# A change to a kernel

A Trainium2 kernel in raw Bass. Each change is traced through the code before it is run; then its result is given, and at the end why.

## The inputs

From the reference program:

~~~python
kernel_name = 'mk_decoder_postln_d1_seqx_r8_675d49'
~~~

The reference program's inputs, by name, type and shape:

~~~text
x: float32 [4, 256, 256]
itok_BxS_13_99985: int32 [4, 256]
ctx_2048: float32 [4, 256, 256]
L0_attn_q_proj: float32 [256, 256]
L0_attn_k_proj: float32 [256, 256]
L0_attn_v_proj: float32 [256, 256]
L0_attn_o_proj: float32 [256, 256]
L0_ffn_Wr: float32 [256, 4]
L0_ffn_br: float32 [4]
L0_ffn_Wg: float32 [4, 256, 1024]
L0_ffn_Wu: float32 [4, 256, 1024]
L0_ffn_Wd: float32 [4, 1024, 256]
~~~

## The kernel

This version passes the check below. Parts that the changes do not touch are left out, as marked.

~~~python
from contextlib import ExitStack
import numpy as np
import concourse.bass as bass
import concourse.mybir as mybir
F32, F16, BF16, I32 = mybir.dt.float32, mybir.dt.float16, mybir.dt.bfloat16, mybir.dt.int32
ALU, ACT, AX = mybir.AluOpType, mybir.ActivationFunctionType, mybir.AxisListType
P = 128
B, S, D = 4, 256, 256
H, DK = 16, 16
E, F = 4, 1024
T = B * S
NT = T // P
TB = S // P
NK = D // P
NF = F // P
NS = NT + E - 1
G = 4
# ... lines 18 to 21 left out
SLOT = 64
ROW = D + 2
VOCAB_PART = 12500 // E
W_SCALE = 256.0
EPS = 1e-5
# ... lines 27 to 34 stand in the diff
NR3 = (E - 1) * T + NS * P
CH = 1024
NCTX = E * NK * D // CH
EW = 2 * NK * F + NF * D
NCH = NCTX + E * EW // CH
RING = 4
# ... lines 41 to 46 stand in the diff
    with ctx:
        def sb(name, shape, dt):
            return ctx.enter_context(nc.sbuf_tensor(name, shape, dt))
        def sem(name):
            return ctx.enter_context(nc.semaphore(name))
        wf_hi = sb("wf_hi", [P, E * EW], F16)
# ... lines 53 to 58 left out
        identF = sb("identF", [P, P], F32)
        identH = sb("identH", [P, P], F16)
        identB = sb("identB", [P, P], BF16)
        before = sb("before", [P, P], F16)
        ones = sb("ones", [P, P], F16)
        maskS = sb("maskS", [P, G, P], BF16)
# ... lines 65 to 81 stand in the diff
        base_e = sb("base_e", [P, E], F32)
        where = sb("where", [P, NS, E], F32)
        pos = sb("pos", [P, NS], F32)
        pos_i = sb("pos_i", [P, NS], I32)
        tile_ge = sb("tile_ge", [P, NS, E - 1], F32)
        tile_e = sb("tile_e", [P, NS], F32)
        tile_i = sb("tile_i", [P, 2, NS], I32)
        wr_sb = sb("wr_sb", [P, NK, E], F32)
        br_sb = sb("br_sb", [P, E], F32)
        lg = sb("lg", [P, NS, E], F32)
        ex = sb("ex", [P, NS, E], F32)
        ohf = sb("ohf", [P, NS, E], F32)
        top = sb("top", [P, NS], F32)
        valid = sb("valid", [P, NS], F32)
        off = sb("off", [P, NS], F32)
# ... lines 97 to 107 left out
        def carve(shape, dt):
            n = int(np.prod(shape))
            size = n * (4 if dt in (F32, I32) else 2)
            a = arena[:, at[0] // 4:(at[0] + size) // 4]
            at[0] += size
            assert at[0] <= ARENA, at[0]
            if dt != F32:
                a = a.bitcast(dt)
            names = "abcd"[:len(shape)]
            return a.rearrange(f"p ({' '.join(names)}) -> p {' '.join(names)}", **dict(zip(names, shape)))
# ... lines 118 to 141 left out
        XS = carve([NS, ROW], F32)
        X2 = carve([NS, ROW], F32)
        a_hi = [carve([NK, P], F16) for _ in range(2)]
        a_lo = [carve([NK, P], F16) for _ in range(2)]
        sg = carve([F], F32)
        hh = carve([F], F32)
# ... lines 148 to 154 stand in the diff
        ps = ctx.enter_context(nc.psum_tensor("ps", [P, 8, 512], F32))
        def ps16(k, rows=slice(0, P)):
            return ps[rows, k, :].bitcast(F16)
        sorted2 = nc.dram_tensor("sorted2", [NS * P, ROW], F32, kind="Internal").ap()
        sorted3 = nc.dram_tensor("sorted3", [NR3, ROW], F32, kind="Internal").ap()
        in_ids, in_wo, in_xtok, in_r = (sem(n) for n in ("in_ids", "in_wo", "in_xtok", "in_r"))
        in_wqkv = [sem(f"in_wqkv{k}") for k in range(NK)]
        in_xT = [sem(f"in_xT{b}") for b in range(B)]
        in_ch = [sem(f"in_ch{r}") for r in range(RING)]
        in_late = [sem(f"in_late{r}") for r in range(LATE)]
        const_z, const_r, const_s, const_m, const_q2, fillrow = (sem(n) for n in (
            "const_z", "const_r", "const_s", "const_m", "const_q2", "fillrow"))
        filled = sem("filled")
        w_hi, w_lo, x_hi, x_lo, c_hi, c_lo = (sem(n) for n in ("w_hi", "w_lo", "x_hi", "x_lo", "c_hi", "c_lo"))
        proj_qk, proj_v, qkv_hi, qkv_lo = (sem(n) for n in ("proj_qk", "proj_v", "qkv_hi", "qkv_lo"))
        kT_rdy, qT_rdy, kT_done, q_even, q_odd = (sem(n) for n in ("kT_rdy", "qT_rdy", "kT_done", "q_even", "q_odd"))
        s_rdy, maxed, m_neg, mT_rdy, mT_done, m_row = (sem(n) for n in (
            "s_rdy", "maxed", "m_neg", "mT_rdy", "mT_done", "m_row"))
        st_rdy, exped, p_lo, av_rdy, o_read, o_norm = (sem(n) for n in (
            "st_rdy", "exped", "p_lo", "av_rdy", "o_read", "o_norm"))
# ... lines 175 to 194 stand in the diff
            return (1, 7, 4, 6)[tt] if tt < 2 * TB else 7
        bank_kT, bank_qT = bank_qk, bank_v
        def bank_mT(b):
# ... lines 198 to 207 left out
        def chunk_src(c):
            return ring[:, (c % RING) * CH:(c % RING + 1) * CH]
        xT_st = ring[:, 0:NK * T].rearrange("p (k t) -> p k t", k=NK)
        wqkv_st = ring[:, NK * T:NK * (T + 3 * D)].rearrange("p (k n) -> p k n", k=NK)
        wo_st = ring[:, NK * (T + 3 * D):NK * (T + 4 * D)].rearrange("p (k n) -> p k n", k=NK)
        xTv_hi = xT_hi[:, :].rearrange("p (k t) -> p k t", k=NK)
# ... lines 214 to 221 stand in the diff
            r = n % RING
            return ring[:, r * CH:(r + 1) * CH], in_ch[r], 16 * (n // RING + 1)
        block = ctx.enter_context(nc.Block())
        @block.sync
        def _(sp):
            sp.dma_start(ids_sb[:, :], ids).then_inc(in_ids, 16)
            sp.dma_start(xT_st[:, :, 0:S], xT[:, :, 0:S]).then_inc(in_xT[0], 16)
            for k in range(NK):
                sp.dma_start(wqkv_st[:, k], wqkvT[:, k]).then_inc(in_wqkv[k], 16)
            for b in range(1, B):
                sp.dma_start(xT_st[:, :, b * S:(b + 1) * S], xT[:, :, b * S:(b + 1) * S]).then_inc(in_xT[b], 16)
            sp.dma_start(wo_st, woT).then_inc(in_wo, 16)
# ... lines 234 to 240 left out
            def load(n):
# ... lines 242 to 253 left out
                dst, arrived, _ = staged(n)
                sp.dma_start(dst, src).then_inc(arrived, 16)
            def max_rows(b):
                sp.wait_ge(mT_done, b + 1)
                for par in range(2):
                    row = par * SLOT + 3 * DK
# ... lines 260 to 273 left out
            sp.wait_ge(scat2, 16 * NT)
            for i in range(NS):
                sp.dma_start(XS[:, i, :], sorted2[i * P:(i + 1) * P, :]).then_inc(ld2[i], 16)
            while n < NCH:
                load(n)
                n += 1
            sp.wait_ge(row_rdy, 1)
            for i in range(NS):
# ... lines 282 to 288 stand in the diff
            links = [0]
            def link(ins):
                links[0] += 1
                ins.then_inc(link_g, 1)
                pool.wait_ge(link_g, links[0])
            g.iota(tiles[:, :], pattern=[[1, NS]], base=0, channel_multiplier=0,
# ... lines 295 to 301 stand in the diff
            g.memset(reset_e[:, :, :], 1.0)
            g.memset(ones[:, :].bitcast(F32), float(np.array([0x3C003C00], np.uint32).view(np.float32)[0]))
            g.memset(identH[:, :].bitcast(F32), 0.0)
# ... lines 305 to 310 stand in the diff
                g.memset(Qs[j][:, :, 3, :], 0.0)
                g.memset(Ks[j][:, :, 3, :], 0.0)
            link(g.affine_select(out=identH[:, :], in_=identH[:, :], compare_op=ALU.not_equal, fill=1.0,
                                 base=0, pattern=[[-1, P]], channel_multiplier=1))
# ... lines 315 to 320 left out
            g.affine_select(out=identB[:, :], in_=identB[:, :], compare_op=ALU.not_equal, fill=1.0,
                            base=0, pattern=[[-1, P]], channel_multiplier=1)
            g.affine_select(out=maskS[:, :, :], in_=maskS[:, :, :], compare_op=ALU.is_ge, fill=NEG,
                            base=0, pattern=[[0, G], [-1, P]], channel_multiplier=1).then_inc(const_m, 1)
            g.memset(identF[:, :], 0.0)
            link(g.memset(maskT[:, :, :].bitcast(F32), 0.0))
            g.affine_select(out=identF[:, :], in_=identF[:, :], compare_op=ALU.not_equal, fill=1.0,
                            base=0, pattern=[[-1, P]], channel_multiplier=1)
            g.affine_select(out=maskT[:, :, :], in_=maskT[:, :, :], compare_op=ALU.is_ge, fill=NEG,
                            base=0, pattern=[[0, G], [1, P]], channel_multiplier=-1).then_inc(const_m, 1)
# ... lines 331 to 343 left out
            def scatter2(b):
                for j in range(TB):
                    tt = TB * b + j
                    pool.wait_ge(x1_rdy, tt + 1)
                    g.indirect_dma_start(sorted2[:, :], bass.IndirectOffsetOnAxis(ap=pos_i[:, tt:tt + 1], axis=0),
                                         X1[:, tt, :], None, bounds_check=NS * P - 1,
                                         oob_is_err=False).then_inc(scat2, 16)
            for n in range(STEPS):
# ... lines 352 to 359 left out
                g.tensor_tensor(Pl[n % 2][:, c], Pf[:, c], Ph[n % 2][:, c], ALU.subtract).then_inc(p_lo, 1)
                if n >= 3 * NG + 1 and n - 3 * NG - 1 < B - 2:
                    if n == 3 * NG + 1:
                        pool.wait_ge(filled, 32)
                        pool.wait_ge(pos_rdy, 1)
                    scatter2(n - 3 * NG - 1)
            pool.wait_ge(mv1, NT - TB)
            inv_std(mv[:, :, 1], TB, rs1)
            scatter2(B - 2)
            pool.wait_ge(mv1, NT)
# ... lines 370 to 386 stand in the diff
                pool.wait_ge(ve3, i + 1)
                g.tensor_tensor(rstd[:, p:p + 1], veps[:, p:p + 1], minus_half[:, 0:1], ALU.pow).then_inc(rs3, 1)
                pool.wait_ge(f3, i + 1)
                g.indirect_dma_start(out, bass.IndirectOffsetOnAxis(ap=out_i[:, p:p + 1], axis=0),
                                     fin[p], None, bounds_check=T - 1,
                                     oob_is_err=False).then_inc(scat_out[p], 16)
# ... lines 393 to 397 left out
        def _(act):
# ... lines 399 to 483 left out
            def exps_router(part):
                first, last = PARTS[part]
# ... lines 486 to 490 left out
            for s in range(NS + 6):
# ... lines 492 to 501 left out
                if 0 <= i < NS:
# ... lines 503 to 505 left out
                    a.activation(sg[:, 0:D], ps[:, 2, 0:D], ACT.Silu, scale=1 / W_SCALE).then_inc(sg2, 1)
                i = s - 2
                if 0 <= i < NS:
# ... lines 509 to 511 left out
                    a.activation(h_hi[:, 0:NK], ps[:, 3, 0:D].rearrange("p (k t) -> p k t", k=NK),
                                 ACT.Copy).then_inc(h2hi, 1)
                i = s - 5
                if 0 <= i < NS:
                    act.wait_ge(x2T_rdy, i + 1)
                    if i >= 1:
# ... lines 518 to 531 stand in the diff
                    act.wait_ge(gu_b, i - 1)
                a.activation(a_hi[p], ps[:, 6, 0:D].rearrange("p (k t) -> p k t", k=NK), ACT.Copy).then_inc(a3hi, 1)
            def silu(i, half):
                act.wait_ge((gu_a, gu_b)[half], i + 1)
                if not (isinstance(i, int) and i < 1):
                    act.wait_ge(h3, 2 * i + half - 1)
                a.activation(sg[:, half * 512:(half + 1) * 512], ps[:, 2 * half, :], ACT.Silu,
                             scale=1 / W_SCALE).then_inc(sg3, 1)
            def h_hi3(i):
                act.wait_ge(h3T, i + 1)
                if not (isinstance(i, int) and i < 1):
                    act.wait_ge(y3, i)
# ... lines 544 to 551 stand in the diff
                if not last:
                    x_hi3(i + 1, 1 - p)
                silu(i, 1)
# ... lines 555 to 561 stand in the diff
            tile(NS - 1, (NS - 1) % 2, last=True)
            act.wait_ge(y3, NS - 1)
            for c in range(2):
                act.wait_ge(endT, c + 1)
                a.activation(h_hi[:, 4 * c:4 * c + 4], ps[:, 4 + c, :].rearrange("p (k t) -> p k t", t=P),
                             ACT.Copy).then_inc(end_hi, 1)
        @block.vector
        def _(dve):
            v = nc.vector
            links = [0]
            def link(ins):
                links[0] += 1
                ins.then_inc(link_v, 1)
                dve.wait_ge(link_v, links[0])
            def split_lo(n):
                dve.wait_ge(c_hi, n + 1)
# ... lines 578 to 585 stand in the diff
                link(v.tensor_tensor(tile_ge[:, :, :], tiles[:, :].unsqueeze(2).to_broadcast([P, NS, E - 1]),
                                     end_e[:, 0:E - 1].unsqueeze(1).to_broadcast([P, NS, E - 1]), ALU.is_ge))
                link(v.reduce_sum(tile_e[:, :], tile_ge[:, :, :], AX.X))
                v.tensor_copy(tile_i[:, which, :], tile_e[:, :]).then_inc(tile_rdy, 1)
            def running():
                link(v.tensor_tensor_scan(run[:, :, :].rearrange("p e i -> p (e i)"),
                                          reset[:, :, :].rearrange("p e i -> p (e i)"),
                                          cnt[:, :, :].rearrange("p e i -> p (e i)"), 0.0, ALU.mult, ALU.add))
            def counts():
                dve.wait_ge(cnt_rdy, 1)
                v.tensor_copy(cum[:, 0:NT, :], ps[:, 7, 0:NT * E].rearrange("p (i e) -> p i e", e=E))
                v.tensor_copy(cnt[:, :, 0:NT], ps[:, 7, 256:256 + NT * E].rearrange("p (i e) -> p e i", e=E)
                              ).then_inc(cnt_sb, 1)
            def slots():
                link(v.tensor_tensor(base_e[:, :], end_e[:, :], nt_e[:, :], ALU.subtract))
                link(v.tensor_tensor(run[:, :, 0:NT], run[:, :, 0:NT], cnt[:, :, 0:NT], ALU.subtract))
                link(v.scalar_tensor_tensor(out=run[:, :, 0:NT], in0=base_e[:, :].unsqueeze(2).to_broadcast([P, E, NT]),
                                            scalar=float(P), in1=run[:, :, 0:NT], op0=ALU.mult, op1=ALU.add))
                link(v.tensor_tensor(where[:, 0:NT, :], cum[:, 0:NT, :],
                                     run[:, :, 0:NT].rearrange("p e i -> p i e"), ALU.add))
# ... lines 606 to 658 stand in the diff
                                     jump[:, 0:E - 1].unsqueeze(1).to_broadcast([P, NS, E - 1]), ALU.mult))
                link(v.reduce_sum(tile_row[:, :], tile_ge[:, :, :], AX.X))
                v.tensor_tensor(row_i[:, :], tile_row[:, :], steps[:, :], ALU.add).then_inc(row_rdy, 1)
# ... lines 662 to 667 left out
            v.tensor_tensor(oh[:, 0:NT, :].rearrange("p i e -> p e i"), ge[:, 0:E, :], ge[:, 1:E + 1, :],
                            ALU.subtract).then_inc(oh_rdy, 1)
# ... lines 670 to 705 left out
            def maxima(b, g):
                n = NG * b + g
                dst = Mx[:, :, :, 2 * g:2 * g + 2].rearrange("p t r a -> p t a r")
# ... lines 709 to 730 left out
            def outputs(b, g):
# ... lines 732 to 742 left out
                dst = On[:, :, g * G * DK:(g + 1) * G * DK]
                for q in range(TB):
                    ins = v.tensor_tensor(dst[:, q].rearrange("p (a c) -> p a c", c=DK), Oa[:, q * G:(q + 1) * G, :],
# ... lines 746 to 800 left out
            for step in range(STEPS):
# ... lines 802 to 825 left out
                if 1 <= step < STEPS - 1 and n < ATT_CHUNKS:
                    split_lo(n)
                    n += 1
                if projected_at(step) is not None:
                    proj_lo(projected_at(step))
# ... lines 831 to 837 stand in the diff
            stats1(B - 2)
            norm1(B - 2)
            o_lo(B - 1)
            split_lo(n)
# ... lines 842 to 844 left out
            norm1(B - 1)
            while n < NCH - LAST:
                split_lo(n)
# ... lines 848 to 860 stand in the diff
                                    a_hi[s % 2], ALU.subtract).then_inc(a2lo, 1)
                j = s - 3
                if 0 <= j < NS:
# ... lines 864 to 866 left out
                    v.scalar_tensor_tensor(out=res[j % 2], in0=ps[:, (4, 7)[j % 2], 0:D], scalar=inv,
                                           in1=XS[:, j, 0:D], op0=ALU.mult, op1=ALU.add).then_inc(r2, 1)
# ... lines 869 to 879 left out
                if 0 <= i < NS:
                    dve.wait_ge(h2hi, i + 1)
                    v.tensor_tensor(h_lo[:, 0:NK], ps[:, 3, 0:D].rearrange("p (k t) -> p k t", k=NK),
                                    h_hi[:, 0:NK], ALU.subtract).then_inc(h2lo, 1)
                if 0 <= j < NS:
                    dve.wait_ge(bn2, j + 1)
                    v.bn_aggr(mv[:, j % 2, :], st[:, j % 2, :]).then_inc(mv2, 1)
                i = s - 4
                if 0 <= i < NS:
# ... lines 889 to 904 stand in the diff
                                a_hi[p], ALU.subtract).then_inc(a3lo, 1)
            def gated(i, half):
                dve.wait_ge(sg3, 2 * i + half + 1)
                if not (isinstance(i, int) and i < 1):
                    dve.wait_ge(h3T, i)
                v.scalar_tensor_tensor(out=hh[:, half * 512:(half + 1) * 512], in0=ps[:, 2 * half + 1, :], scalar=inv,
                                       in1=sg[:, half * 512:(half + 1) * 512],
                                       op0=ALU.mult, op1=ALU.mult).then_inc(h3, 1)
            def h_lo3(i):
                dve.wait_ge(h3hi, i + 1)
                v.tensor_tensor(h_lo, ps[:, 4:6, :].rearrange("p c (k t) -> p (c k) t", t=P), h_hi,
                                ALU.subtract).then_inc(h3lo, 1)
            def statistics(i, p, scattered):
                row = XS[:, bass.ds(i, 1), :].rearrange("p o d -> p (o d)")
                dve.wait_ge(y3, i + 1)
                if scattered is not None:
                    dve.wait_ge(scat_out[p], 16 * scattered)
                v.scalar_tensor_tensor(out=res[p], in0=ps[:, 7, 0:D], scalar=row[:, D + 1:D + 2],
                                       in1=row[:, 0:D], op0=ALU.mult, op1=ALU.add).then_inc(r3, 1)
                dve.wait_ge(r3, i + 1)
                v.bn_stats(st[:, p, :], res[p]).then_inc(bn3, 1)
                dve.wait_ge(bn3, i + 1)
                v.tensor_copy(out_i[:, p:p + 1], row[:, D:D + 1])
                v.bn_aggr(mv[:, p, :], st[:, p, :]).then_inc(mv3, 1)
            def finish(i, p):
                dve.wait_ge(rs3, i + 1)
# ... lines 931 to 950 stand in the diff
            tile(NS - 1, 0, last=True, scattered=(NS - 2) // 2)
            for c in range(2):
                dve.wait_ge(end_hi, c + 1)
                v.tensor_tensor(h_lo[:, 4 * c:4 * c + 4], ps[:, 4 + c, :].rearrange("p (k t) -> p k t", t=P),
                                h_hi[:, 4 * c:4 * c + 4], ALU.subtract).then_inc(end_lo, 1)
# ... lines 956 to 959 left out
        def _(pe):
            t = nc.tensor
            def count(bank, first, last):
                n = (last - first) * E
# ... lines 964 to 969 stand in the diff
                        last = t.matmul(dst, xs(k), ws(k), start=(k == 0 and m == 0), stop=(k == nk - 1 and m == 2))
                return last
            def keep_warm(n, moving, bank=6):
                for _ in range(n):
                    t.matmul(ps[:, bank, 0:moving.shape[-1]], ones[:, :], moving, start=True, stop=True)
            pe.wait_ge(const_r, 1)
            pe.wait_ge(oh_rdy, 1)
# ... lines 977 to 1060 left out
            def values(b, g):
# ... lines 1062 to 1070 left out
                for i in range(G):
                    h = G * g + i
                    for qt, parts in ((0, ((0, 0),)), (1, ((1, 0), (2, 1)))):
                        dst = ps[:, 6, (qt * G + i) * w:(qt * G + i + 1) * w]
# ... lines 1075 to 1156 left out
            experts = [pe.value_load(tile_i[0:1, 0, i:i + 1], min_val=0, max_val=E - 1) for i in range(NS)]
# ... lines 1158 to 1160 left out
            for s in range(NS + 7):
# ... lines 1162 to 1169 left out
                if 0 <= i < NS:
                    if i == 0:
                        pe.wait_ge(c_lo, CTX_AT + NCTX)
                    expert = experts[i]
# ... lines 1174 to 1188 left out
                if 0 <= i < NS:
                    expert = experts[i]
# ... lines 1191 to 1205 left out
                if 0 <= i < NS:
                    if i == 0:
                        pe.wait_ge(in_r, 32)
# ... lines 1209 to 1237 stand in the diff
                    at_ = lambda k, n=n: expert * EW + (n * NK + k) * F + half * 512
                    last = three(ps[:, 2 * half + n, :], lambda k: a_hi[p][:, k], lambda k: a_lo[p][:, k],
                                 lambda k: wf_hi[:, bass.ds(at_(k), 512)],
                                 lambda k: wf_lo[:, bass.ds(at_(k), 512)], NK)
# ... lines 1242 to 1248 stand in the diff
                                       identF[:, :])
# ... lines 1250 to 1290 stand in the diff
                last = t.transpose(ps[:, 4 + k // 4, (k % 4) * P:(k % 4 + 1) * P], hh[:, k * P:(k + 1) * P],
                                   identF[:, :])
                if k % 4 == 3:
                    last.then_inc(endT, 1)
            pe.wait_ge(a3lo, NS)
            keep_warm(WARM_END, wf_hi[:, 0:512])
            pe.wait_ge(mv3, NS - 1)
# ... lines 1298 to 1304 left out
def kernel(x, itok_BxS_13_99985, ctx_2048, L0_attn_q_proj, L0_attn_k_proj, L0_attn_v_proj, L0_attn_o_proj,
# ... lines 1306 to 1315 left out
    wf = [np.concatenate([chunked(np.asarray(w)[e]).reshape(P, -1) for w in (L0_ffn_Wg, L0_ffn_Wu, L0_ffn_Wd)],
                         axis=1) for e in range(E)]
# ... lines 1318 to 1336 left out
~~~

## The check

Each version is built for the chip and then run in the instruction-level simulator with its race detector on. The run must end, and the outputs must be finite and agree with the reference within bounds. A version can fail by a data race, a semaphore race, a deadlock, NaN or inf, wrong values, a read of memory that it has not written, or a refusal by the build. The simulator fills memory that was never written with NaN and refuses most reads of bytes that still belong to an earlier tile. The race detector takes semaphore waits and drains, with what follows from them, as order. Queue order serves between TensorE's matmuls and transposes, except in the row-tile case below; on another engine it does not order a compute instruction's write after an earlier compute instruction's read, whatever the distance. It also counts as data races, when nothing orders them, two engines on one PSUM bank and 32-partition quadrant, reads included; two matmuls from different row tiles of one tiling mode into one bank and quadrant; and two Pool instructions in which different Q7 cores both read or both write the same 16 partitions, the cores being counted from each operand's start partition. A wait on an engine's compute instruction covers its earlier compute instructions. Most reads of SBUF or PSUM bytes last written under another tensor's name are refused, padding included.

## Change 1, to the kernel above

~~~diff
--- before.py
+++ after.py
@@ -27,8 +27,9 @@
 NEG = -3.0e38
 PAD_TOKEN = 4096.0
 NOWHERE = 8192.0
-PARTS = ((0, 7), (7, NS))
-PART_BANK = (6, 1)
+PARTS = ((0, 4), (4, 8), (8, 10), (10, NS))
+PART_BANK = (6, 1, 6, 1)
+WIDE = max(b - a for a, b in PARTS) + 1
 PEEL = 4
 LOOPS = (NS - 1 - PEEL) // 2
 assert PEEL + 2 * LOOPS + 1 == NS
@@ -41,6 +42,8 @@
 LATE = 7
 LAST = 5
 WARM_START, WARM_GAP, WARM_END = 30, 8, 5
+WARM_SCATTER, WARM_LOAD = 10, 6
+SCATTER_LAG = PARTS[0][1] + 3
 DOWN = 2 * NK * F
 def build(nc, x_tok, xT, ids, wqkvT, woT, ctxT, Wr, br, Wf, out):
     ctx = ExitStack()
@@ -65,17 +68,18 @@
         maskT = sb("maskT", [P, G, P], BF16)
         fill = sb("fill", [P, ROW], F32)
         steps = sb("steps", [P, NS], F32)
-        region = sb("region", [P, E], F32)
         tiles = sb("tiles", [P, NS], F32)
-        reset = sb("reset", [P, E, NS], F32)
+        reset = sb("reset", [P, E, NT], F32)
         reset_e = sb("reset_e", [P, NS, E], F32)
-        cum = sb("cum", [P, NS, E], F32)
+        region_h = sb("region_h", [P, WIDE, E], F16)
+        oh_sum = sb("oh_sum", [P, len(PARTS), E], F16)
+        cum = sb("cum", [P, NT, E], F32)
         minus_half = sb("minus_half", [P, NS], F32)
         ids_sb = sb("ids_sb", [P, NT], I32)
         ge = sb("ge", [P, E + 1, NT], F32)
         oh = sb("oh", [P, NS, E], F16)
-        cnt = sb("cnt", [P, E, NS], F32)
-        run = sb("run", [P, E, NS], F32)
+        cnt = sb("cnt", [P, E, NT], F32)
+        run = sb("run", [P, E, NT], F32)
         over = sb("over", [P, E, NT], F32)
         nt_e = sb("nt_e", [P, E], F32)
         end_e = sb("end_e", [P, E], F32)
@@ -148,7 +152,6 @@
         h_hi = carve([NF, P], F16)
         h_lo = carve([NF, P], F16)
         x2T = carve([NK, P], F32)
-        xrow = carve([D], F32)
         res = [carve([D], F32) for _ in range(2)]
         fin = [carve([D], F32) for _ in range(2)]
         late = [carve([CH], F32) for _ in range(LATE)]
@@ -175,20 +178,21 @@
         oT_rdy, oT_hi, oT_lo, wo_rdy, res1, bn1, mv1, rs1, x1_rdy = (sem(n) for n in (
             "oT_rdy", "oT_hi", "oT_lo", "wo_rdy", "res1", "bn1", "mv1", "rs1", "x1_rdy"))
         link_v, link_g = sem("link_v"), sem("link_g")
-        oh_rdy, cnt_rdy, cnt_sb, pos_rdy, tile_rdy = (sem(n) for n in ("oh_rdy", "cnt_rdy", "cnt_sb", "pos_rdy", "tile_rdy"))
+        oh_rdy, sum_rdy, cnt_rdy, cnt_sb, pos_rdy, tile_rdy = (sem(n) for n in (
+            "oh_rdy", "sum_rdy", "cnt_rdy", "cnt_sb", "pos_rdy", "tile_rdy"))
         scat2, scat3 = sem("scat2"), sem("scat3")
         scat_out = [sem(f"scat_out{i}") for i in range(2)]
         ld2 = [sem(f"ld2_{i}") for i in range(NS)]
-        ld3 = [sem(f"ld3_{i}") for i in range(PEEL + 2)]
+        ld3 = [sem(f"ld3_{i}") for i in range(NS)]
         a2T, a2hi, a2lo, z_rdy, sg2, h2, h2T, h2hi, h2lo, y2, r2, bn2, mv2, rs2, x2_rdy, x2T_rdy, x2T_sb, lg_rdy = (
             sem(n) for n in ("a2T", "a2hi", "a2lo", "z_rdy", "sg2", "h2", "h2T", "h2hi", "h2lo", "y2", "r2", "bn2", "mv2",
                              "rs2", "x2_rdy", "x2T_rdy", "x2T_sb", "lg_rdy"))
-        lg_sb, ex_rdy, w_rdy, row_rdy = (sem(n) for n in ("lg_sb", "ex_rdy", "w_rdy", "row_rdy"))
+        lg_sb, ex_rdy, w_rdy, row_rdy, valid_rdy = (sem(n) for n in ("lg_sb", "ex_rdy", "w_rdy", "row_rdy", "valid_rdy"))
         p_lo_last = sem("p_lo_last")
         endT, end_hi, end_lo = sem("endT"), sem("end_hi"), sem("end_lo")
-        a3T, a3hi, a3lo, gu_a, gu_b, sg3, h3, h3T, h3hi, h3lo, y3, r3, bn3, mv3, ve3, xrow_rdy, rs3, f3 = (
+        a3T, a3hi, a3lo, gu_a, gu_b, sg3, h3, h3T, h3hi, h3lo, y3, r3, bn3, mv3, ve3, rs3, f3 = (
             sem(n) for n in ("a3T", "a3hi", "a3lo", "gu_a", "gu_b", "sg3", "h3", "h3T", "h3hi", "h3lo", "y3",
-                             "r3", "bn3", "mv3", "ve3", "xrow_rdy", "rs3", "f3"))
+                             "r3", "bn3", "mv3", "ve3", "rs3", "f3"))
         def bank_qk(tt):
             return (0, 2, 3, 5)[tt] if tt < 2 * TB else 0
         def bank_v(tt):
@@ -214,8 +218,14 @@
         xTv_lo = xT_lo[:, :].rearrange("p (k t) -> p k t", k=NK)
         ATT_CHUNKS = NCH - LATE - RING
         CTX_AT = 8
-        ORDER = list(range(NCTX, NCH))
-        ORDER = ORDER[:CTX_AT] + list(range(NCTX)) + ORDER[CTX_AT:]
+        per = EW // CH
+        gate_up_of = [[NCTX + e * per + c for c in range(DOWN // CH)] for e in range(E)]
+        down_of = [[NCTX + e * per + c for c in range(DOWN // CH, per)] for e in range(E)]
+        ORDER = (gate_up_of[0] + gate_up_of[1] + list(range(NCTX)) + gate_up_of[2] + down_of[0] + gate_up_of[3] +
+                 down_of[1] + down_of[2] + down_of[3])
+        assert ORDER.index(NCTX - 1) == CTX_AT + NCTX - 1
+        assert min(ORDER.index(c) for c in gate_up_of[3] + down_of[3]) >= ATT_CHUNKS
+        assert all(ORDER.index(c) < NCH - LAST for e in range(E) for c in gate_up_of[e])
         def staged(n):
             if n >= NCH - LATE:
                 return late[n - (NCH - LATE)], in_late[n - (NCH - LATE)], 16
@@ -282,7 +292,7 @@
                 row = sp.value_load(row_i[0:1, i:i + 1], min_val=0, max_val=NR3 - P)
                 if i == 0:
                     sp.wait_ge(scat3, 16 * NS)
-                sp.dma_start(XS[:, i, :], sorted3[bass.ds(row, P), :]).then_inc(ld3[min(i, PEEL + 1)], 16)
+                sp.dma_start(XS[:, i, :], sorted3[bass.ds(row, P), :]).then_inc(ld3[i], 16)
         @block.gpsimd
         def _(pool):
             g = nc.gpsimd
@@ -295,7 +305,7 @@
                    allow_small_or_imprecise_dtypes=True)
             g.iota(steps[:, :], pattern=[[P, NS]], base=0, channel_multiplier=0,
                    allow_small_or_imprecise_dtypes=True)
-            g.iota(region[:, :], pattern=[[T, E]], base=0, channel_multiplier=0,
+            g.iota(region_h[:, :, :], pattern=[[0, WIDE], [T // P, E]], base=0, channel_multiplier=0,
                    allow_small_or_imprecise_dtypes=True)
             g.memset(cnt[:, :, :], 0.0)
             g.memset(reset[:, :, :], 1.0)
@@ -305,6 +315,7 @@
             link(g.memset(before[:, :].bitcast(F32), 0.0))
             g.memset(reset[:, :, 0:1], 0.0)
             g.memset(reset_e[:, :, 0:1], 0.0)
+            g.memset(region_h[:, WIDE - 1, :], 0.0)
             g.affine_select(out=before[:, :], in_=before[:, :], compare_op=ALU.is_ge, fill=1.0,
                             base=0, pattern=[[-1, P]], channel_multiplier=1).then_inc(const_r, 1)
             for j in range(2):
@@ -370,17 +381,28 @@
             inv_std(mv[:, :, 1], TB, rs1)
             scatter2(B - 1)
             for i in range(NS):
+                pool.wait_ge(ld2[i], 16)
+            g.tensor_scalar(valid[:, :], XS[:, :, D], float(T), None, ALU.is_lt).then_inc(valid_rdy, 1)
+            g.tensor_copy(X2[:, :, D:D + 1], XS[:, :, D:D + 1]).then_inc(valid_rdy, 1)
+            pool.wait_ge(valid_rdy, 1)
+            g.tensor_scalar(off[:, :], valid[:, :], -NOWHERE, NOWHERE, ALU.mult, ALU.add).then_inc(valid_rdy, 1)
+            pool.wait_ge(valid_rdy, 3)
+            def scatter3(i):
+                part = sum(i >= b for _, b in PARTS)
+                pool.wait_ge(pos_rdy, part + 2)
+                pool.wait_ge(w_rdy, part + 1)
+                g.indirect_dma_start(sorted3[:, :], bass.IndirectOffsetOnAxis(ap=pos_i[:, i:i + 1], axis=0),
+                                     X2[:, i, :], None, bounds_check=NR3 - 1,
+                                     oob_is_err=False).then_inc(scat3, 16)
+            for i in range(NS):
                 pool.wait_ge(mv2, i + 1)
                 link(g.tensor_scalar(veps[:, i % 2:i % 2 + 1], mv[:, i % 2, 1:2], EPS, None, ALU.add))
                 g.tensor_tensor(rstd[:, i % 2:i % 2 + 1], veps[:, i % 2:i % 2 + 1], minus_half[:, 0:1],
                                 ALU.pow).then_inc(rs2, 1)
-            for part, (first, last) in enumerate(PARTS):
-                pool.wait_ge(pos_rdy, part + 2)
-                pool.wait_ge(w_rdy, part + 1)
-                for i in range(first, last):
-                    g.indirect_dma_start(sorted3[:, :], bass.IndirectOffsetOnAxis(ap=pos_i[:, i:i + 1], axis=0),
-                                         X2[:, i, :], None, bounds_check=NR3 - 1,
-                                         oob_is_err=False).then_inc(scat3, 16)
+                if i >= SCATTER_LAG:
+                    scatter3(i - SCATTER_LAG)
+            for i in range(NS - SCATTER_LAG, NS):
+                scatter3(i)
             def back(i, p):
                 pool.wait_ge(mv3, i + 1)
                 g.tensor_scalar(veps[:, p:p + 1], mv[:, p, 1:2], EPS, None, ALU.add).then_inc(ve3, 1)
@@ -518,14 +540,10 @@
                         act.wait_ge(lg_rdy, i)
                     a.activation(x2T, ps[:, 5, 0:D].rearrange("p (k t) -> p k t", k=NK),
                                  ACT.Copy).then_inc(x2T_sb, 1)
-                for part, (_, last) in enumerate(PARTS[:-1]):
+                for part, (_, last) in enumerate(PARTS):
                     if s == last + 6:
                         exps_router(part)
             exps_router(len(PARTS) - 1)
-            def x_row(i):
-                act.wait_ge(a3T, i)
-                a.activation(xrow, XS[:, bass.ds(i, 1), 0:D].rearrange("p o d -> p (o d)"),
-                             ACT.Copy).then_inc(xrow_rdy, 1)
             def x_hi3(i, p):
                 act.wait_ge(a3T, i + 1)
                 if not (isinstance(i, int) and i < 2):
@@ -544,8 +562,6 @@
                 a.activation(h_hi, ps[:, 4:6, :].rearrange("p c (k t) -> p (c k) t", t=P),
                              ACT.Copy).then_inc(h3hi, 1)
             def tile(i, p, first=False, last=False):
-                if not isinstance(i, int):
-                    x_row(i + 1)
                 silu(i, 0)
                 if not first:
                     h_hi3(i - 1)
@@ -555,7 +571,6 @@
             x_hi3(0, 0)
             for i in range(PEEL):
                 tile(i, i % 2, first=i == 0)
-            act.wait_ge(ld3[PEEL + 1], 16 * (NS - PEEL - 1))
             with act.Fori(0, LOOPS) as it:
                 for p in range(2):
                     tile(2 * it + PEEL + p, p)
@@ -578,8 +593,8 @@
                 v.scalar_tensor_tensor(out=chunk_dst(ORDER[n], False), in0=staged(n)[0], scalar=W_SCALE,
                                        in1=chunk_dst(ORDER[n], True), op0=ALU.mult,
                                        op1=ALU.subtract).then_inc(c_lo, 1)
-            def slot_tiles(which, n):
-                link(v.tensor_tensor(over[:, :, :], run[:, :, n - 1:n].to_broadcast([P, E, NT]),
+            def slot_tiles(which, totals):
+                link(v.tensor_tensor(over[:, :, :], totals.to_broadcast([P, E, NT]),
                                      steps[:, 0:NT].unsqueeze(1).to_broadcast([P, E, NT]), ALU.is_gt))
                 link(v.reduce_sum(nt_e[:, :], over[:, :, :], AX.X))
                 link(v.tensor_tensor_scan(end_e[:, :], reset[:, 0, 1:1 + E], nt_e[:, :], 0.0, ALU.mult, ALU.add))
@@ -606,53 +621,49 @@
                 link(v.tensor_tensor(where[:, 0:NT, :], where[:, 0:NT, :], oh[:, 0:NT, :], ALU.mult))
                 link(v.reduce_sum(pos[:, 0:NT], where[:, 0:NT, :], AX.X))
                 v.tensor_copy(pos_i[:, 0:NT], pos[:, 0:NT]).then_inc(pos_rdy, 1)
-            def logits(part):
-                r = slice(*PARTS[part])
-                n = r.stop - r.start
-                dve.wait_ge(lg_rdy, r.stop)
+            def counted(part):
+                n = PARTS[part][1] - PARTS[part][0]
+                return ps[:, PART_BANK[part], 256:256 + (n + 1) * E].rearrange("p (i e) -> p i e", e=E)
+            def route(part):
+                first, last = PARTS[part]
+                r, n = slice(first, last), last - first
+                dve.wait_ge(lg_rdy, last)
                 dve.wait_ge(in_r, 32)
-                v.tensor_scalar(valid[:, r], XS[:, r, D], float(T), None, ALU.is_lt)
-                v.tensor_copy(X2[:, r, D:D + 1], XS[:, r, D:D + 1])
                 link(v.tensor_tensor(lg[:, r, :], ps[:, PART_BANK[part], 0:n * E].rearrange("p (i e) -> p i e", e=E),
                                      br_sb[:, :].unsqueeze(1).to_broadcast([P, n, E]), ALU.add))
                 link(v.tensor_reduce(top[:, r], lg[:, r, :], AX.X, ALU.max))
-                v.tensor_tensor(lg[:, r, :], lg[:, r, :], top[:, r].unsqueeze(2).to_broadcast([P, n, E]),
-                                ALU.subtract).then_inc(lg_sb, 1)
-            def top_expert(part):
-                r = slice(*PARTS[part])
-                n = r.stop - r.start
-                dve.wait_ge(lg_sb, part + 1)
-                link(v.tensor_scalar(ohf[:, r, :], lg[:, r, :], 0.0, None, ALU.is_ge))
+                peak = top[:, r].unsqueeze(2).to_broadcast([P, n, E])
+                link(v.tensor_tensor(ohf[:, r, :], lg[:, r, :], peak, ALU.is_ge))
                 link(v.tensor_tensor_scan(where[:, r, :].rearrange("p i e -> p (i e)"),
                                           reset_e[:, r, :].rearrange("p i e -> p (i e)"),
                                           ohf[:, r, :].rearrange("p i e -> p (i e)"), 0.0, ALU.mult, ALU.add))
                 link(v.scalar_tensor_tensor(out=ohf[:, r, :], in0=where[:, r, :], scalar=1.0, in1=ohf[:, r, :],
                                             op0=ALU.is_equal, op1=ALU.mult))
+                if part == 0:
+                    dve.wait_ge(valid_rdy, 3)
                 v.tensor_tensor(oh[:, r, :], ohf[:, r, :], valid[:, r].unsqueeze(2).to_broadcast([P, n, E]),
                                 ALU.mult).then_inc(oh_rdy, 1)
-            def top_weight(part):
-                r = slice(*PARTS[part])
-                dve.wait_ge(ex_rdy, part + 1)
-                v.tensor_scalar(off[:, r], valid[:, r], -NOWHERE, NOWHERE, ALU.mult, ALU.add)
-                link(v.reduce_sum(top[:, r], ex[:, r, :], AX.X))
-                link(v.reciprocal(top[:, r], top[:, r]))
-                v.tensor_scalar(X2[:, r, D + 1], top[:, r], 1 / W_SCALE, None, ALU.mult).then_inc(w_rdy, 1)
+                v.tensor_tensor(lg[:, r, :], lg[:, r, :], peak, ALU.subtract).then_inc(lg_sb, 1)
+                if part + 1 < len(PARTS):
+                    dve.wait_ge(oh_rdy, part + 2)
+                    with nc.allow_low_precision(reason="whole numbers up to NS are exact in float16"):
+                        v.tensor_reduce(oh_sum[:, part, :], oh[:, 0:last, :].rearrange("p i e -> p e i"), AX.X,
+                                        ALU.add).then_inc(sum_rdy, 1)
             def places(part):
                 first, last = PARTS[part]
                 r, n = slice(first, last), last - first
                 dve.wait_ge(cnt_rdy, part + 2)
-                dve.wait_ge(scat2, 16 * NT)
-                v.tensor_copy(cnt[:, :, r], ps[:, PART_BANK[part], 256:256 + n * E].rearrange("p (i e) -> p e i", e=E))
-                link(v.tensor_tensor(cum[:, r, :], ps[:, PART_BANK[part], 0:n * E].rearrange("p (i e) -> p i e", e=E),
-                                     region[:, :].unsqueeze(1).to_broadcast([P, n, E]), ALU.add))
-                running()
-                link(v.tensor_tensor(cum[:, r, :], cum[:, r, :], cnt[:, :, r].rearrange("p e i -> p i e"),
-                                     ALU.subtract))
-                link(v.tensor_tensor(where[:, r, :], cum[:, r, :],
-                                     run[:, :, r].rearrange("p e i -> p i e"), ALU.add))
-                link(v.tensor_tensor(where[:, r, :], where[:, r, :], oh[:, r, :], ALU.mult))
+                if part == 0:
+                    dve.wait_ge(scat2, 16 * NT)
+                link(v.tensor_tensor(where[:, r, :], counted(part)[:, 0:n, :], oh[:, r, :], ALU.mult))
                 link(v.reduce_sum(pos[:, r], where[:, r, :], AX.X))
                 v.tensor_tensor(pos_i[:, r], pos[:, r], off[:, r], ALU.add).then_inc(pos_rdy, 1)
+            def top_weight(part):
+                r = slice(*PARTS[part])
+                dve.wait_ge(ex_rdy, part + 1)
+                link(v.reduce_sum(top[:, r], ex[:, r, :], AX.X))
+                link(v.reciprocal(top[:, r], top[:, r]))
+                v.tensor_scalar(X2[:, r, D + 1], top[:, r], 1 / W_SCALE, None, ALU.mult).then_inc(w_rdy, 1)
             def tile_rows():
                 link(v.tensor_scalar(jump[:, :], nt_e[:, :], float(-P), float(T), ALU.mult, ALU.add))
                 link(v.tensor_tensor(tile_ge[:, :, :], tile_ge[:, :, :],
@@ -831,7 +842,7 @@
                 if step == 3 * NG - 1:
                     dve.wait_ge(cnt_sb, 1)
                     running()
-                    slot_tiles(0, NT)
+                    slot_tiles(0, run[:, :, NT - 1:NT])
                 elif step == 3 * NG:
                     slots()
             outputs(B - 1, NG - 1)
@@ -848,13 +859,6 @@
                 n += 1
             inv = 1 / W_SCALE
             for s in range(NS + 6):
-                for part, (_, last) in enumerate(PARTS[:-1]):
-                    if s == last + 6:
-                        logits(part)
-                        top_expert(part)
-                    elif s == last + 7:
-                        top_weight(part)
-                        places(part)
                 if s < NS:
                     dve.wait_ge(a2hi, s + 1)
                     v.tensor_tensor(a_lo[s % 2], ps[:, 0, 0:D].rearrange("p (k t) -> p k t", k=NK),
@@ -889,16 +893,20 @@
                     dve.wait_ge(rs2, i + 1)
                     v.tensor_scalar(X2[:, i, 0:D], res[i % 2], mv[:, i % 2, 0:1], rstd[:, i % 2:i % 2 + 1],
                                     ALU.subtract, ALU.mult).then_inc(x2_rdy, 1)
+                for part, (_, last) in enumerate(PARTS):
+                    if s == last + 6:
+                        route(part)
+                    elif s == last + 7:
+                        places(part)
+                        top_weight(part)
             last = len(PARTS) - 1
-            logits(last)
-            top_expert(last)
+            places(last - 1)
+            top_weight(last - 1)
+            route(last)
+            places(last)
             top_weight(last)
-            places(last)
-            slot_tiles(1, NS)
+            slot_tiles(1, counted(last)[:, PARTS[last][1] - PARTS[last][0], :].unsqueeze(2))
             tile_rows()
-            while n < NCH:
-                split_lo(n)
-                n += 1
             def x_lo3(i, p):
                 dve.wait_ge(a3hi, i + 1)
                 v.tensor_tensor(a_lo[p], ps[:, 6, 0:D].rearrange("p (k t) -> p k t", k=NK),
@@ -931,20 +939,30 @@
                 dve.wait_ge(mv3, i + 1)
                 v.tensor_scalar(fin[p], res[p], mv[:, p, 0:1], rstd[:, p:p + 1],
                                 ALU.subtract, ALU.mult).then_inc(f3, 1)
-            def tile(i, p, first=False, last=False, scattered=None):
+            def tile(i, p, last=False, scattered=None):
                 gated(i, 0)
-                if not first:
-                    h_lo3(i - 1)
+                h_lo3(i - 1)
                 if not last:
                     x_lo3(i + 1, 1 - p)
                 gated(i, 1)
-                if not first:
-                    statistics(i - 1, 1 - p, scattered)
-                if not first and not last:
+                statistics(i - 1, 1 - p, scattered)
+                if not last:
                     finish(i - 1, 1 - p)
             x_lo3(0, 0)
-            for i in range(PEEL):
-                tile(i, i % 2, first=i == 0, scattered=(i - 1) // 2 if i >= 3 else None)
+            for _ in range(2):
+                split_lo(n)
+                n += 1
+            gated(0, 0)
+            x_lo3(1, 1)
+            for _ in range(2):
+                split_lo(n)
+                n += 1
+            gated(0, 1)
+            while n < NCH:
+                split_lo(n)
+                n += 1
+            for i in range(1, PEEL):
+                tile(i, i % 2, scattered=(i - 1) // 2 if i >= 3 else None)
             with dve.Fori(0, LOOPS) as it:
                 for p in range(2):
                     tile(2 * it + PEEL + p, p, scattered=it + (PEEL + p - 1) // 2)
@@ -964,6 +982,22 @@
                 onehot = oh[:, first:last, :].rearrange("p i e -> p (i e)")
                 t.matmul(ps[:, bank, 0:n], before[:, :], onehot, start=True, stop=True)
                 t.matmul(ps[:, bank, 256:256 + n], ones[:, :], onehot, start=True, stop=True).then_inc(cnt_rdy, 1)
+            def rank(part):
+                first, last = PARTS[part]
+                n = last - first
+                dst = ps[:, PART_BANK[part], 256:256 + (n + 1) * E].rearrange("p (i e) -> p i e", e=E)
+                pe.wait_ge(oh_rdy, part + 2)
+                t.matmul(dst, ones[:, :], region_h[:, WIDE - 1 - n:WIDE, :], start=True, stop=False)
+                if part:
+                    pe.wait_ge(sum_rdy, part)
+                    t.matmul(dst, ones[:, :], oh_sum[:, part - 1, :].unsqueeze(1).to_broadcast([P, n + 1, E]),
+                             start=False, stop=False)
+                t.matmul(dst[:, 0:n, :], before[:, :], oh[:, first:last, :], start=False, stop=False)
+                for j in range(n):
+                    last_one = t.matmul(dst[:, j + 1:n + 1, :], ones[:, :],
+                                        oh[:, first + j, :].unsqueeze(1).to_broadcast([P, n - j, E]),
+                                        start=False, stop=j == n - 1)
+                last_one.then_inc(cnt_rdy, 1)
             def three(dst, x_h, x_l, w_h, w_l, nk):
                 for k in range(nk):
                     for m, (xs, ws) in enumerate(((x_h, w_h), (x_h, w_l), (x_l, w_h))):
@@ -1209,29 +1243,22 @@
                     pe.wait_ge(x2T_sb, i + 1)
                     part = sum(i >= last for _, last in PARTS)
                     bank, col = PART_BANK[part], i - PARTS[part][0]
+                    if part >= 2 and col == 0:
+                        pe.wait_ge(pos_rdy, part)
                     for k in range(NK):
                         last = t.matmul(ps[:, bank, col * E:(col + 1) * E], x2T[:, k], wr_sb[:, k, :],
                                         start=(k == 0), stop=(k == NK - 1))
                     last.then_inc(lg_rdy, 1)
-                for part, (first, last) in enumerate(PARTS[:-1]):
+                for part, (_, last) in enumerate(PARTS[:-1]):
                     if s == last + 6:
-                        pe.wait_ge(oh_rdy, part + 2)
-                        count(PART_BANK[part], first, last)
-            pe.wait_ge(oh_rdy, len(PARTS) + 1)
-            count(PART_BANK[-1], *PARTS[-1])
-            def expert_of(i):
-                return pe.value_load(tile_i[0:1, 1, bass.ds(i, 1)], min_val=0, max_val=E - 1)
+                        rank(part)
+            rank(len(PARTS) - 1)
             def x_T3(i):
-                if isinstance(i, int):
-                    pe.wait_ge(ld3[i], 16)
-                    rows = XS[:, i, :]
-                else:
-                    pe.wait_ge(xrow_rdy, i - PEEL)
-                    rows = xrow
-                if not (isinstance(i, int) and i < 1):
+                pe.wait_ge(ld3[i], 16)
+                if i >= 1:
                     pe.wait_ge(a3lo, i)
                 for k in range(NK):
-                    last = t.transpose(ps[:, 6, k * P:(k + 1) * P], rows[:, k * P:(k + 1) * P], identF[:, :])
+                    last = t.transpose(ps[:, 6, k * P:(k + 1) * P], XS[:, i, k * P:(k + 1) * P], identF[:, :])
                 last.then_inc(a3T, 1)
             def gate_up(p, half, expert):
                 for n in range(2):
@@ -1242,7 +1269,7 @@
                 last.then_inc((gu_a, gu_b)[half], 1)
             def h_T3(i):
                 pe.wait_ge(h3, 2 * i + 2)
-                if not (isinstance(i, int) and i < 1):
+                if i >= 1:
                     pe.wait_ge(h3lo, i)
                 for k in range(NF):
                     last = t.transpose(ps[:, 4 + k // 4, (k % 4) * P:(k % 4 + 1) * P], hh[:, k * P:(k + 1) * P],
@@ -1250,41 +1277,39 @@
                 last.then_inc(h3T, 1)
             def down(i, expert):
                 pe.wait_ge(h3lo, i + 1)
-                if not (isinstance(i, int) and i < 1):
+                if i == 0:
+                    pe.wait_ge(c_lo, NCH)
+                else:
                     pe.wait_ge(mv3, i)
                 three(ps[:, 7, 0:D], lambda k: h_hi[:, k], lambda k: h_lo[:, k],
                       lambda k: wf_hi[:, bass.ds(expert * EW + DOWN + k * D, D)],
                       lambda k: wf_lo[:, bass.ds(expert * EW + DOWN + k * D, D)], NF).then_inc(y3, 1)
-            def tile(i, p, before=None, first=False, last=False):
-                expert = expert_of(i)
+            def tile(i):
+                p = i % 2
                 pe.wait_ge(a3lo, i + 1)
-                if not first:
+                if i >= 1:
                     pe.wait_ge(h3, 2 * i)
-                gate_up(p, 0, expert)
-                if not first:
+                gate_up(p, 0, experts[i])
+                if i >= 1:
                     h_T3(i - 1)
-                if not last:
+                if i + 1 < NS:
                     x_T3(i + 1)
-                gate_up(p, 1, expert)
-                if not first:
-                    down(i - 1, expert_of(i - 1) if before is None else before)
-                return expert
+                gate_up(p, 1, experts[i])
+                if i >= 1:
+                    down(i - 1, experts[i - 1])
             pe.wait_ge(pos_rdy, len(PARTS) + 1)
-            keep_warm(2 * WARM_GAP, wf_hi[:, 0:512])
+            keep_warm(WARM_SCATTER, wf_hi[:, 0:512])
+            pe.wait_ge(tile_rdy, 2)
+            experts = [pe.value_load(tile_i[0:1, 1, i:i + 1], min_val=0, max_val=E - 1) for i in range(NS)]
             pe.wait_ge(scat3, 16 * NS)
-            keep_warm(WARM_GAP + 2, wf_hi[:, 0:512])
-            pe.wait_ge(tile_rdy, 2)
-            pe.wait_ge(c_lo, NCH)
+            keep_warm(WARM_LOAD, wf_hi[:, 0:512])
+            pe.wait_ge(c_lo, NCH - LAST)
             pe.wait_ge(lg_sb, len(PARTS))
             x_T3(0)
             keep_warm(WARM_GAP // 2, wf_hi[:, 0:512], bank=4)
-            expert = tile(0, 0, first=True)
-            for i in range(1, PEEL):
-                expert = tile(i, i % 2, before=expert)
-            with pe.Fori(0, LOOPS) as it:
-                expert = tile(2 * it + PEEL, 0)
-                tile(2 * it + PEEL + 1, 1, before=expert)
-            expert = tile(NS - 1, (NS - 1) % 2, last=True)
+            for i in range(NS):
+                tile(i)
+            expert = experts[NS - 1]
             pe.wait_ge(h3, 2 * NS)
             pe.wait_ge(h3lo, NS - 1)
             for k in range(NF):
~~~

### Trace

1. The diff in order.
 - Constants: `PARTS` becomes four parts, `PART_BANK` (6,1,6,1), `WIDE`, `SCATTER_LAG`.
 - SBUF: `region` goes; `region_h`, `oh_sum` come; `reset`, `cum`, `cnt`, `run` shrink to NT; `xrow` leaves the arena.
 - Semaphores: `sum_rdy`, `valid_rdy`, `ld3` of NS; `xrow_rdy` goes.
 - `ORDER` is regrouped; SP increments `ld3[i]`.
 - Pool: `region_h` constants, `valid`, `off`, the X2 token column, interleaved `scatter3`.
 - ACT: `x_row` and one `ld3` wait go.
 - DVE: `route`, `places`, `top_weight` rewritten and moved; the last weight splits move into stage 3.
 - PE: `rank` replaces the stage-2 `count`; stage 3 is unrolled and `c_lo` waits are split.

2. Numbers: NT=8, NS=11, parts (0,4),(4,8),(8,10),(10,11), WIDE=5, SCATTER_LAG=7. NCTX=2, EW=6144, per=6, NCH=26, ATT_CHUNKS=15. `ORDER` is 4+4+2+4+2+4+2+2+2=26 distinct chunks. Context ends at index 9, as asserted. Expert 3 starts at index 16, at least 15. The gate/up chunks end at index 19, below 21. All three asserts hold. The source computation in `load` is left out.

3. Is `region_h` complete before PE reads it? The iota precedes `link(g.memset(before...))`, whose wait covers it. The memset of row 4 follows, then the `affine_select` carrying `const_r`, which PE awaits. Its values 0, 8, 16, 24 times 128 ones give 0, 1024, 2048, 3072 = T*e. Slices for n=4,2,1 are rows 0:5, 2:5, 3:5, each ending in the zero row. That closes the old `region` add.

4. Is `rank` arithmetically the old place? `before[p,j]` is 1 where p<j, so that matmul adds the exclusive rank. For n=4, j=0 adds tile 0 to columns 1..4, and j=3 adds tile 3 to column 4. `oh_sum[part-1]` holds tiles 0..first-1. Column i is T*e + earlier count + rank, and column n is the total over tiles 0..last-1. The fp16 sums are at most 10, inside `allow_low_precision`. Dropping `run` and `cum` loses nothing.

5. Written bits: the first matmul has start=True over all n+1 columns, setting every bit later adds rely on. It also clears bits of the logits columns 0:n*E in that bank. Does that damage an open group? `rank(part)` waits `oh_rdy` part+2, which follows the DVE read of those logits, and their groups are finished. A stop on a narrower slice has no hardware effect, as the Trainium skill's PSUM page says of `last_mm`. Closed for the values.

6. Banks reused. Tile 8 writes bank 6 after `pos_rdy`>=2, that is the end of `places(0)`. Tile 10 writes bank 1 after `pos_rdy`>=3, the end of `places(1)`. `places(0)` reads bank 6 while tiles 4..7 write bank 1. `keep_warm` in bank 6 waits `pos_rdy` 5, after `places(2)`. `gate_up` in bank 1 follows `tile_rdy` 2, after the DVE read of the totals. Any `keep_warm` inside the stage-2 loop is in lines left out.

7. Deadlock around `route`: it moved from the start of DVE iteration last+6 to its end, while PE waits for it at the end of its own iteration last+6. DVE s=10 first waits for tile 10's `a2hi`, tile 7's `y2`, tile 8's `h2hi` and tile 6's `rs2`. Does any need PE s=11? ACT's printed offsets (s-1 for `sg2`, s-2 for `h2hi`) match PE stages of the same s. `y2` at s-3 would match DVE, but the PE offsets are left out. If PE did `y2` at s-4 this would be a cycle; nothing printed points that way. ACT's `exps_router(0)` at the end of s=10 needs only `lg_sb` 1, and its earlier stages feed DVE s=10 first.

8. Loop ends. DVE s reaches 16: `route` at 10, 14, 16; `places` at 11, 15. After the loop come `places(2)`, `top_weight(2)`, `route(3)`, `places(3)`, `top_weight(3)`. `places(2)` waits `cnt_rdy` 4 from `rank(2)` at PE s=16, needing `oh_rdy` 4 and `sum_rdy` 2, both given. `route(3)` waits `lg_rdy` 11; tile 10 needs `pos_rdy` 3 from DVE s=15. `rank(3)` needs `oh_rdy` 5 and `sum_rdy` 3. ACT's last part is s=17, outside range(17), so `exps_router(3)` runs once.

9. DVE hazards within `route`. ohf reads `lg` and is linked before `lg` is overwritten. The reduce into `oh_sum` waits `oh_rdy` part+2. Does `top_weight` overwrite `top` while the subtraction reads it? It waits `ex_rdy`, given after `lg_sb`, which the subtraction carries. `places` reads one PSUM input and fp16 `oh`; for part 3, `cnt_rdy` 5 implies `oh_rdy` 5. `slot_tiles(1, ...)` takes one PSUM operand, [P,E,1] broadcast. All legal.

10. Pool's `valid`: all 11 `ld2` waits precede it. `wait_ge(valid_rdy, 1)` has two increments outstanding, both Pool's and in order, so the first meets it. `off` then reads `valid`, and 3 is awaited by Pool and by DVE in `route(0)`. X2 column D is a different column from the DVE writes. XS loads follow `scat2` 128, so stage 1 has finished with X1; stage 3 reloads XS only after `scat3`, after these reads.

11. `scatter3`: at i=7 it does row 0 and waits `pos_rdy` 2 and `w_rdy` 1 from DVE s=11. DVE s=11 needs `rs2` 8, issued just before by Pool; `mv2` 9 is not needed. Rows 0..3 go in the loop, 4..10 after, 11 in all, so `scat3` reaches 176. The `pos_rdy` wait covers earlier DVE writes of X2[:, i, 0:D]. Invalid rows get 8192, above NR3-1=4479, and are dropped.

12. Stage 3. DVE has n=21, splits 21,22, then 23,24, then 25. PE starts gate/up after `c_lo` 21, which includes every gate/up chunk; `down(0)` waits 26. DVE gives `gated(0,0)`, `x_lo3(1,1)`, `gated(0,1)` in the order PE and ACT need, and reaches 26 before `tile(1)`. The late splits write down columns only, disjoint from the concurrent `gate_up` reads.

13. Removed `xrow` and the bulk `ld3` wait: PE now waits `ld3[i]` before reading XS row i. DVE `statistics(i)` waits `y3` i+1, which PE gives after `ld3[i]`. Rows SP still loads are others. ACT no longer reads XS. `res`, `fin` and `late` shift down 1024 bytes; the printed late loads come after `scat2`, while lines 260 to 273 are left out.

14. Resources. Listed semaphores total about 142, under the 256 on the core, of which some are reserved. SBUF shrinks. PE value loads in stage 3 are 11, against about nine traced before, beside stage 2's 11; the register limit is not stated by the Trainium skill.

15. Weighing: no printed line gives a fault. The riskiest new access is the reuse of banks 6 and 1 for parts 2 and 3, closed by `if part >= 2 and col == 0: pe.wait_ge(pos_rdy, part)`. The residual risks are the hidden PE stage offsets of step 7 and the shifted `late` buffers. The forecast is a pass.

Verdict before the run: it passes the check (chance of passing: 82 in 100).

### Result

The version passed the check. It also gave the right result on a Trainium2 chip.

## Why change 1 passed

A near version failed with a data race:

~~~text
PsumBankConflict: PSUM bank conflict (core 0): DVE READ(ps) and the earlier PE WRITE(ps) both use PSUM bank 6, partitions 0-31, and nothing orders them: the earlier instruction is PE instruction #1347 and engine DVE is only synchronized with PE instructions through #1342.
Prior Instruction I-4008 :  PE Matmult out=[dt.float32@ps_set+3328:[[4096, 128], [1, 20]]] in=[dt.float16@region_h_set:[[20, 128], [1, 20]], dt.float16@ones_set:[[128, 128], [1, 128]]] start_tensor_calc=True stop_tensor_calc=False tile_size=(128, 128) tile_position=(0, 0) 
[cut]
~~~

From that version to this one:

~~~diff
--- before.py
+++ after.py
@@ -987,4 +987,5 @@
                 n = last - first
                 dst = ps[:, PART_BANK[part], 256:256 + (n + 1) * E].rearrange("p (i e) -> p i e", e=E)
+                pe.wait_ge(oh_rdy, part + 2)
                 t.matmul(dst, ones[:, :], region_h[:, WIDE - 1 - n:WIDE, :], start=True, stop=False)
                 if part:
@@ -992,5 +993,4 @@
                     t.matmul(dst, ones[:, :], oh_sum[:, part - 1, :].unsqueeze(1).to_broadcast([P, n + 1, E]),
                              start=False, stop=False)
-                pe.wait_ge(oh_rdy, part + 2)
                 t.matmul(dst[:, 0:n, :], before[:, :], oh[:, first:last, :], start=False, stop=False)
                 for j in range(n):
@@ -1250,5 +1250,5 @@
                                         start=(k == 0), stop=(k == NK - 1))
                     last.then_inc(lg_rdy, 1)
-                for part, (_, last) in enumerate(PARTS):
+                for part, (_, last) in enumerate(PARTS[:-1]):
                     if s == last + 6:
                         rank(part)
~~~

The place most easily broken is the first matmul of `rank(part)`. It writes region constants from column 256 of `PART_BANK[part]`, the bank whose columns `0:n*E` hold the logits that DVE reads in `route(part)`. The columns are disjoint, but the race detector counts any two engines on one PSUM bank and 32-partition quadrant. The check states this rule, and the Trainium skill's PSUM page says such accesses collide on hardware even at disjoint columns.

The passing version places `pe.wait_ge(oh_rdy, part + 2)` before that matmul. `oh_rdy` comes from the DVE multiply in `route(part)`, after the logits read, so the read is finished.

The near version had this wait only before the `before` matmul. Its message names a PE write at 3328 = 6*512 + 256, with `[1, 20]` = (4+1)*4 elements, from `region_h`, start true and stop false: the first matmul of `rank(0)`. The DVE read of bank 6 is likely the `lg` add in `route(0)`: the waits that DVE had passed cover PE through #1342 but not #1347. In the earlier kernel, `pe.wait_ge(oh_rdy, part + 2)` stood before `count`.

The near version differs in a second place: its loop ran over all of `PARTS`. PE's `range(NS + 7)` reaches s = 17 = 11 + 6, so `rank(3)` would have been issued in the loop and again after it. The message is about `rank(0)`, so this second difference did not make the reported conflict, and it was not run alone.

After the reads by `places`, reuse of the banks is held by `if part >= 2 and col == 0: pe.wait_ge(pos_rdy, part)`. Dropping that line was not run.

The trace in hindsight. Step 7 is inexact in one point: it calls ACT's offset s-1 for `sg2` printed, but the line that sets `i` there is left out, and only `i = s - 2` before `h2hi` is printed. Step 5 decided the case: it ties the `oh_rdy` wait at the top of `rank` to the DVE read of the logits, though it closes that point mainly for values rather than as a bank conflict. Step 15 named the `pos_rdy` wait as the riskiest point; the near run broke at the `oh_rdy` wait instead. Recounted: the semaphore total of 142, `scat3` at 176 and the last row 4479 all hold. Steps 2, 6, 7 and 13 leaned on left-out lines. The pass settles the doubt over the PE offsets in step 7 and over the shifted `late` buffers in step 13, and the build settles the register doubt in step 14.

To carry over. When a new matmul with constant operands is put at the head of a group in a PSUM bank that another engine still reads, check that the wait for that reader stands before this first write, not only before the first matmul that needs the reader's result; disjoint columns do not help.
